# A change to a kernel

A Trainium2 kernel in raw Bass. Each change is traced through the code before it is run; then its result is given, and at the end why.

## The inputs

The reference program's inputs, by name, type and shape:

~~~text
x: float32 [12500, 64]
src: int32 [412500]
dst: int32 [412500]
edge_attr_64: float32 [412500, 64]
L1_gnn_u: float32 [1, 64]
L1_gnn_w1a: float32 [128, 64]
L1_gnn_b1a: float32 [64]
L1_gnn_w1b: float32 [64, 64]
L1_gnn_b1b: float32 [64]
L1_gnn_w2a: float32 [128, 64]
L1_gnn_b2a: float32 [64]
L1_gnn_w2b: float32 [64, 64]
L1_gnn_b2b: float32 [64]
~~~

## The kernel

This version passes the check below. Parts that the changes do not touch are left out, as marked.

~~~python
from contextlib import ExitStack
import concourse.bass as bass
from concourse import mybir
P = 128
TILE = 128
TILES = 8
RING = 4
WINDOW = 64
SPAN = 7
TPS = 18
WIDE = 96
GATHERED = 196
LAG = 3
BY_VECTOR = (3, 8, 13)
CHUNK = 7
# ... lines 16 to 23 left out
AX = mybir.AxisListType
RMAX = bass.bass_isa.ReduceOp.max
def gnn_kernel(nc, x, src, dst, src_c, dst_c, attr, w1a, b1a, w1b, b1b, w2a, b2a, w2b, b2b, out):
    n_nodes, D = out.shape
    NT = x.shape[0] // P
    NCH = NT // CHUNK
    NG = attr.shape[0]
    CW = CHUNK * P
    RW = CHUNK * D
    BANK = 512
    COLS = NT * P + WINDOW
# ... lines 35 to 40 left out
    NS = NC // TPS
    KEYS = SPAN * NT
    HK = KEYS // 2
# ... lines 44 to 48 left out
    with ExitStack() as ctx:
        def sb(name, shape, dt=F32):
            return ctx.enter_context(nc.sbuf_tensor(name, shape, dt))
        def sem(name):
            return ctx.enter_context(nc.semaphore(name))
        tables = [nc.dram_tensor(f"table{k}", [NT * P, D], F32).ap() for k in range(3)]
        psum = ctx.enter_context(nc.psum_tensor("psum", [P, 8 * BANK], F32))
        def bank(b, width=BANK):
            return psum[:, b * BANK:b * BANK + width]
# ... lines 58 to 62 left out
        ring = sb("ring", [P, RING, TILES, D])
# ... lines 64 to 82 left out
        x_rows = sb("x_rows", [P, NT, D])
        rows = sb("rows", [P, NT, D])
        arena = sb("arena", [P, COLS])
# ... lines 86 to 94 stand in the diff
        def in_thirds(n, partitions=P):
            used[0] += n
            assert used[0] <= NT * 3 * D // 2
            return thirds_f[0:partitions, used[0] - n:used[0]]
        src_i = in_thirds(NG * TILES).bitcast(I32)
        dst_t = in_thirds(NC)
# ... lines 101 to 116 stand in the diff
            return arena[:, at_[0] - n:at_[0]]
        dst_i = scratch(NG * TILES).bitcast(I32)
# ... lines 119 to 123 left out
        assert at_[0] <= COLS
        last, minus_first = span_all[:, 0:NG], span_all[:, NG:2 * NG]
# ... lines 126 to 138 stand in the diff
        src_loaded = sem("src_loaded")
        src_narrowed = sem("src_narrowed")
        weights_loaded = sem("weights_loaded")
        pool_consts = sem("pool_consts")
        consts = sem("consts")
# ... lines 144 to 151 stand in the diff
        firsts_spread = sem("firsts_spread")
        limits_reduced = sem("limits_reduced")
        src_c_loaded = sem("src_c_loaded")
        dst_c_loaded = sem("dst_c_loaded")
        x_again = sem("x_again")
        late_consts = sem("late_consts")
        split_step = [sem(f"split_step{k}") for k in range(2)]
        sweep_done = [sem(f"sweep_done{k}") for k in range(3)]
# ... lines 160 to 173 left out
        summed = [sem(f"summed{k}") for k in range(3)]
        attr_loaded = [sem(f"attr_loaded{r}") for r in range(RING)]
# ... lines 176 to 199 stand in the diff
                for r in range(RING):
                    body(n * RING + r, n, r)
            for r in range(NG % RING):
                body(NG // RING * RING + r, NG // RING, r)
        def over_chunks(eng, body):
# ... lines 205 to 210 stand in the diff
            before = eng.value_load(plan[0:1, bass.ds(g, 1), 2:3], min_val=0,
                                    max_val=NG * (n_nodes // WINDOW + 1))
            return first, count, before
        def tile_copied(eng, k, s, t):
            if t < 0:
                s, t = s - 1, t + TPS
            if t in BY_VECTOR:
                eng.wait_ge(copied_v[k], s * len(BY_VECTOR) + BY_VECTOR.index(t) + 2)
            else:
                eng.wait_ge(copied_a[k], s * len(ACT_TILES) + ACT_TILES.index(t) + 2)
        def sums_before(s):
            return s * 3 - 2 if not isinstance(s, int) or s > 1 else s + 1
# ... lines 223 to 245 left out
        def chunk_of(dram, c):
            return dram.rearrange("(c t p) d -> c p t d", p=P, t=CHUNK)[bass.ds(c, 1)]\
                .rearrange("c p t d -> (c p) t d")
        def rows_at(buffer, c):
            return buffer[:, bass.ds(c * CHUNK, CHUNK), :]
        def flat(buffer):
            return buffer[:].rearrange("p t d -> p (t d)")
        block = ctx.enter_context(nc.Block())
        @block.sync
        def _(sp):
            sp.dma_start(dst_i, dst).then_inc(dst_loaded, 16)
            sp.dma_start(x_rows[:], tiled(x)).then_inc(x_loaded, 16)
            sp.dma_start(dst_t.bitcast(I32), dst_c).then_inc(dst_c_loaded, 16)
            sp.dma_start(src_t, src_c).then_inc(src_c_loaded, 16)
            sp.dma_start(src_i, src).then_inc(src_loaded, 16)
# ... lines 261 to 285 stand in the diff
                    .then_inc(attr_loaded[r], 16)
# ... lines 287 to 295 stand in the diff
            if REST:
                sp.dma_start(out[FULL * P:n_nodes, :], rows[0:REST, FULL, :]).then_inc(stored, 16)
            sp.wait_ge(stored, 16 * (whole + (FULL > whole * CHUNK) + (REST > 0)))
        @block.gpsimd
        def _(pool):
            nc.gpsimd.memset(ident[:], 0.0).then_inc(pool_consts, 1)
            nc.gpsimd.memset(flat(src_all)[:, NG * TILES:], 0).then_inc(pool_consts, 1)
# ... lines 303 to 319 left out
            for k in range(3):
                pool.wait_ge(table_stored[k], 16 if k == 0 else 16 * NCH)
                def gather(g, n, r):
                    pool.wait_ge(indices_staged[k], g + 1)
                    pool.nop(nofuse=True)
                    for j in range(TILES):
                        pool.indirect_dma_start(
                            ring[:, r, j, :], None, tables[k],
                            bass.IndirectOffsetOnAxis(ap=staged[:, r, j:j + 1], axis=0),
                        ).then_inc(gathered[k][r], 16)
                def gather_some():
                    with pool.Fori(0, GATHERED // RING) as n:
# ... lines 332 to 334 left out
                    either(pool, gather_some, lambda: over_groups(pool, gather))
                else:
# ... lines 337 to 346 stand in the diff
                nc.scalar.copy(staged[:].rearrange("p r t -> p (r t)"), flat(src_all)[:, 0:RING * TILES])\
                    .then_inc(indices_staged[k], RING)
                def body(g, n, r):
                    act.wait_ge(slot_free[k], g + 3)
                    act.nop(nofuse=True)
                    nc.scalar.copy(staged[:, r, :],
                                   flat(src_all)[:, bass.ds((g + RING) * TILES, TILES)])\
                        .then_inc(indices_staged[k], 1)
                    if k == 2:
                        act.wait_ge(msg_used, g + 1)
                        nc.scalar.activation(
                            msg[:, r % 2, :, 0:D], pre[:, r % 2, :].rearrange("p (t d) -> p t d", d=D),
                            ACT.Relu).then_inc(msg_ready, 1)
# ... lines 360 to 372 left out
                def supertile(s, b, n):
                    stage_keys(s + 1, 1 - b)
                    for t in range(TPS):
                        if t in ACT_TILES:
# ... lines 377 to 379 left out
                            nc.scalar.copy(slot_counts(b, t), tile_counts(t)).then_inc(copied_a[k], 1)
                        if t == 2 and not (isinstance(s, int) and s == 0):
# ... lines 382 to 384 left out
                def narrow():
                    act.wait_ge(split_step[k], 7)
                    act.wait_ge(table_stored[k], 16 if k == 0 else 16 * NCH)
# ... lines 388 to 390 left out
                    over_late_groups(act, lambda g, n, r: stage_indices(g, r))
                if k < 2:
# ... lines 393 to 442 stand in the diff
                first, count, before = group_plan(pe, g)
                with pe.Fori(0, count) as v:
                    pe.wait_ge(hit_built[k], before + v + 1)
                    pe.wait_ge(summed[k], before + v + 1)
                    pe.nop(nofuse=True)
                    for j in range(TILES):
# ... lines 449 to 458 stand in the diff
            pe.wait_ge(plan_c_step, 1)
            for q in range(TPS):
                mm = pe.transpose(psum[0:NS, q * P:(q + 1) * P], dst_t[:, q * NS:(q + 1) * NS], ident[:])
            mm.then_inc(tiles_turned, 1)
            pe.wait_ge(plan_c_step, 4)
            for q in range(0, TPS, 4):
                cols = min(4, TPS - q) * NS
# ... lines 466 to 471 stand in the diff
                    pe.wait_ge(gathered[k][r], GROUP_LANDED * (n + 1))
                    scatter(k, g, ring[:, r], D)
                def place_group(g, n, r, sums_done):
# ... lines 475 to 477 left out
                    pe.nop(nofuse=True)
                    for j in range(TILES):
                        mm = pe.matmul(bank(6, WINDOW)[0:D, :], ring[:, r, j, :], hit[:, j, :],
                                       start=(j == 0), stop=(j == TILES - 1))
                    mm.then_inc(scattered[k], 1)
# ... lines 483 to 488 left out
                def apply(s, b, a, z):
# ... lines 490 to 494 left out
                    for c in range(a, z):
                        mm = pe.matmul(bank(4 + b, 3 * D), weights[:, :, c],
                                       thirds[:, c].rearrange("p a d -> p (a d)"),
                                       start=(c == 0), stop=(c == NT - 1))
                    if z == NT:
                        mm.then_inc(applied[k], 1)
                def supertile(s, b, n):
                    static = isinstance(s, int)
                    for t in range(TPS):
# ... lines 504 to 508 left out
                        for a in range(2):
                            mm = pe.matmul(bank(t % 2 * 2 + a, HK), low_ring[:, slot, :],
                                           key_ring[:, slot, a * HK:(a + 1) * HK], start=True, stop=True)
                        mm.then_inc(counted[k], 1)
# ... lines 513 to 521 left out
                def narrow():
                    pe.wait_ge(split_step[k], 7)
                    over_supertiles(pe, supertile)
                    total = sums_before(NS)
                    apply(NS - 1, 1, 0, NT)
                    place_supertile(NS - 2, total)
# ... lines 528 to 562 stand in the diff
                pe.wait_ge(slot_free[2], g + 1)
                for j in range(TILES // 2):
                    mm = pe.matmul(bank(r % 2)[:, j * P:(j + 1) * P],
                                   attr_ring[:, r, j * TILE:(j + 1) * TILE], w_attr[:], start=True, stop=True)
                mm.then_inc(multiplied, 1)
                pe.wait_ge(msg_ready, g + 3)
# ... lines 569 to 637 stand in the diff
            nc.vector.tensor_reduce(windows, dst_3, AX.X, ALU.min).then_inc(plan_step, 1)
            dve.wait_ge(plan_step, 2)
            nc.vector.tensor_scalar(span[:, NG:2 * NG], windows, -1.0, None, ALU.mult).then_inc(plan_step, 1)
# ... lines 641 to 643 left out
            turned = psum[0:NS, 0:TPS * P].rearrange("p (q e) -> p q e", e=P)
            nc.vector.tensor_reduce(col_min[0:NS, :], turned, AX.X, ALU.min).then_inc(plan_c_step, 1)
            nc.vector.tensor_reduce(col_max[0:NS, :], turned, AX.X, ALU.max).then_inc(plan_c_step, 1)
# ... lines 647 to 654 left out
            nc.vector.tensor_reduce(limits[0:NS, 0, 0:1], col_max[0:NS, :], AX.X, ALU.max).then_inc(plan_c_step, 1)
            dve.wait_ge(pool_consts, 9)
            nc.vector.tensor_tensor(col_b[:, 0:TPS], mask[:], number[:, 0:TPS], ALU.mult).then_inc(plan_c_step, 1)
            dve.wait_ge(plan_c_step, 7)
            nc.vector.tensor_reduce(part_no[:], col_b[:, 0:TPS], AX.X, ALU.add).then_inc(plan_c_step, 1)
            dve.wait_ge(plan_c_step, 8)
            nc.vector.tensor_scalar(part_no[:], part_no[:], -float(SPAN), None, ALU.mult).then_inc(plan_c_step, 1)
            dve.wait_ge(plan_c_step, 9)
            nc.vector.tensor_tensor(part_no[:], part_no[:], tick_i[:], ALU.add).then_inc(plan_c_step, 1)
# ... lines 664 to 671 left out
            nc.vector.tensor_tensor(dst_t, dst_t, first_t, ALU.subtract).then_inc(plan_c_step, 1)
# ... lines 673 to 681 left out
            nc.vector.scalar_tensor_tensor(out=keys_high, in0=dst_t.rearrange("p (s t) -> p s t", t=TPS),
                                           scalar=float(NT), in1=src_t.rearrange("p (s t) -> p s t", t=TPS),
                                           op0=ALU.mult, op1=ALU.add).then_inc(plan_c_step, 1)
# ... lines 685 to 690 left out
            nc.vector.tensor_reduce(slot_node[:], work[:, NC:2 * NC].rearrange("p (s t) -> p s t", t=TPS),
                                    AX.X, ALU.add).then_inc(plan_c_step, 1)
# ... lines 693 to 708 left out
            nc.vector.tensor_tensor(dst_rel[:], dst_3, minus_first.unsqueeze(2).to_broadcast([P, NG, TILES]),
                                    ALU.add).then_inc(plan_step, 1)
            nc.vector.tensor_tensor(windows_i, last, minus_first, ALU.add).then_inc(plan_step, 1)
# ... lines 712 to 737 left out
            def split(k):
                rest = work.rearrange("p (t d) -> p t d", d=D)
                step = split_step[k]
                dve.wait_ge(src_narrowed, 1)
                nc.vector.tensor_copy(thirds[:, :, 0, :], rows[:]).then_inc(step, 1)
                dve.wait_ge(step, 1)
                nc.vector.tensor_tensor(rest, rows[:], thirds[:, :, 0, :], ALU.subtract).then_inc(step, 1)
                dve.wait_ge(step, 2)
                nc.vector.tensor_copy(thirds[:, :, 1, :], rest).then_inc(step, 1)
                dve.wait_ge(step, 3)
                nc.vector.tensor_tensor(rest, rest, thirds[:, :, 1, :], ALU.subtract).then_inc(step, 1)
                dve.wait_ge(step, 4)
                nc.vector.tensor_copy(thirds[:, :, 2, :], rest).then_inc(step, 1)
                dve.wait_ge(step, 5)
                dve.wait_ge(table_stored[k], 16 if k == 0 else 16 * NCH)
                for b in range(2):
                    nc.vector.memset(counts[b][:, TPS * KEYS:P * NT], 0.0).then_inc(step, 1)
            def sweep(k):
# ... lines 756 to 769 left out
                def body(g, n, r):
                    first, count, before = group_plan(dve, g)
                    if k == 2:
                        dve.wait_ge(multiplied, g + 1 + RING)
                        dve.wait_ge(gathered[2][r], GROUP_LANDED * (n + 1))
                        dve.wait_ge(msg_ready, g + 1)
                        nc.vector.tensor_tensor(pre[:, r % 2, :], bank(r % 2),
                                                ring[:, r].rearrange("p t d -> p (t d)"), ALU.add)\
                            .then_inc(slot_free[2], 1)
                    dve.wait_ge(rel_step[k], before + g + 1)
                    dve.nop(nofuse=True)
                    nc.vector.tensor_copy(rel_now[:], dst_rel[:, bass.ds(g, 1), :].rearrange("p g t -> p (g t)"))\
                        .then_inc(rel_step[k], 1)
                    with dve.Fori(0, count) as v:
                        dve.wait_ge(rel_step[k], before + g + v + 2)
                        mark_hits(rel_now[:])
                        dve.wait_ge(hit_built[k], before + v + 1)
                        nc.vector.tensor_scalar(rel_now[:], rel_now[:], -float(WINDOW), None, ALU.add)\
                            .then_inc(rel_step[k], 1)
                        window = window_at(first + v * WINDOW, WINDOW)
                        dve.wait_ge(scattered[k], before + v + 1)
                        dve.wait_ge(summed[k], before + v + 1)
                        dve.nop(nofuse=True)
                        nc.vector.tensor_tensor(window, window, bank(2, WINDOW)[0:width, :], ALU.add)\
                            .then_inc(summed[k], 1)
                    nc.vector.memset(tick[:, 0:1], 0.0).then_inc(slot_free[k] if k < 2 else msg_used, 1)
# ... lines 796 to 805 left out
                def add_parts(s, b):
                    dve.wait_ge(applied[k], s + 1)
                    dve.nop(nofuse=True)
                    nc.vector.tensor_reduce(parts[:], bank(4 + b, 3 * D).rearrange("p (a d) -> p d a", a=3),
                                            AX.X, ALU.add).then_inc(parts_ready[k], 1)
# ... lines 811 to 820 left out
                def supertile(s, b, n):
                    static = isinstance(s, int)
                    dve.wait_ge(keys_staged[k], s + 1)
                    done = sums_before(s)
                    for t in range(TPS):
# ... lines 826 to 840 left out
                        if t == 2 and not (static and s == 0):
                            sum_group(s * 2 - 1, done)
                            done = done + 1
                        if t == 4:
                            mark_group(s * 2)
                        if t == 7 and not (static and s < 2):
                            sum_supertile(s - 2, done)
                            done = done + 1
                        if t == 11:
                            sum_group(s * 2, done)
                            done = done + 1
# ... lines 852 to 856 left out
                def narrow():
                    dve.sem_inc(copied_a[k], 1)
                    dve.sem_inc(copied_v[k], 1)
# ... lines 860 to 867 left out
                if k < 2:
                    either(dve, narrow, lambda: over_groups(dve, body))
# ... lines 870 to 929 stand in the diff
    import concourse.bacc as _bacc
# ... lines 931 to 934 left out
    node_rows = -(-n_nodes // (P * CHUNK)) * P * CHUNK
# ... lines 936 to 963 left out
~~~

## The check

Each version is built for the chip and then run in the instruction-level simulator with its race detector on. The run must end, and the outputs must be finite and agree with the reference within bounds. A version can fail by a data race, a semaphore race, a deadlock, NaN or inf, wrong values, a read of memory that it has not written, or a refusal by the build. The simulator fills memory that was never written with NaN and refuses most reads of bytes that still belong to an earlier tile.

## Change 1, to the kernel above

~~~diff
--- before.py
+++ after.py
@@ -86,9 +86,7 @@
         thirds = sb("thirds", [P, NT, 3, D], BF16)
         col_a = sb("col_a", [P, NT])
         col_b = sb("col_b", [P, NT])
-        stage_t = sb("stage_t", [D, 2, CW])
-        inv_count = stage_t[:, 0, :]
-        mean_t = stage_t[:, 1, :]
+        stage_t = sb("stage_t", [D + 1, 2, CW])
         counts = [flat_[:].rearrange("p t d -> p (t d)").bitcast(BF16) for flat_ in (rows, x_rows)]
         thirds_f = thirds[:].rearrange("p t a d -> p (t a d)").bitcast(F32)
         used = [0]
@@ -101,16 +99,21 @@
         src_t = in_thirds(NC).bitcast(I32)
         first_t = in_thirds(NC)
         used[0] = 0
+        table_rows = in_thirds(NT * D).rearrange("p (t d) -> p t d", d=D)
+        stage_r = in_thirds(2 * RW).rearrange("p (b e) -> p b e", b=2)
+        h_t = in_thirds(CW, D + 1)
+        hid_t = h_t
+        used[0] = 0
         attr_ring = in_thirds(RING * TILES // 2 * TILE).rearrange("p (r e) -> p r e", r=RING)
         pre = in_thirds(2 * TILES * D).rearrange("p (b e) -> p b e", b=2)
         msg = in_thirds(2 * TILES * (D + 1)).rearrange("p (b t d) -> p b t d", b=2, t=TILES)
-        stage_r = in_thirds(2 * RW).rearrange("p (b e) -> p b e", b=2)
-        h_t = in_thirds(CW, D)
-        hid_t = in_thirds(CW, D + 1)
         sums = arena[0:D + 1, :]
         work = arena[:, 0:NT * D]
         LIMITS = 24 + -(-TPS // 4)
-        table_rows = arena[:, NT * D:2 * NT * D]
+        ring_flat = ring[:].rearrange("p r t d -> p (r t d)")
+        centred = [ring_flat[:, b * RW:(b + 1) * RW].rearrange("p (t d) -> p t d", d=D) for b in range(2)]
+        squares = [ring_flat[:, (2 + b) * RW:(3 + b) * RW].rearrange("p (t d) -> p t d", d=D) for b in range(2)]
+        col_n = sb("col_n", [P, 2, 4, CHUNK])
         at_ = [NT * D]
         def scratch(n):
             at_[0] += n
@@ -126,13 +129,11 @@
         ident = sb("ident", [P, P])
         eps = sb("eps", [P, 1])
         w_attr = sb("w_attr", [P, 2 * D])
-        w_node = sb("w_node", [D, D])
-        b1a_all = sb("b1a_all", [P, D])
+        w_node = sb("w_node", [D + 1, 2 * D])
         w1b_b = sb("w1b_b", [D + 1, D])
-        count_all = sb("count_all", [D + 1, D])
-        w2a_h = sb("w2a_h", [D, D])
+        w1b_t = sb("w1b_t", [D, D + 1])
         w2a_m = sb("w2a_m", [D, D])
-        b2a_col = sb("b2a_col", [D, 1])
+        w_sums = sb("w_sums", [D + 1, D + 1])
         w2b_b = sb("w2b_b", [D + 1, D])
         dst_loaded = sem("dst_loaded")
         x_loaded = sem("x_loaded")
@@ -144,8 +145,8 @@
         plan_step = sem("plan_step")
         spans_reduced = sem("spans_reduced")
         plan_ready = sem("plan_ready")
-        norm_step = [sem(f"norm_step{k}") for k in range(2)]
-        std_ready = [sem(f"std_ready{k}") for k in range(2)]
+        norm_step = sem("norm_step")
+        std_ready = sem("std_ready")
         table_stored = [sem(f"table_stored{k}") for k in range(3)]
         plan_c_step = sem("plan_c_step")
         tiles_turned = sem("tiles_turned")
@@ -176,24 +177,31 @@
         multiplied = sem("multiplied")
         msg_ready = sem("msg_ready")
         msg_used = sem("msg_used")
-        sums_staged = [sem(f"sums_staged{k}") for k in range(2)]
-        sums_turned = [sem(f"sums_turned{k}") for k in range(2)]
-        sums_taken = [sem(f"sums_taken{k}") for k in range(2)]
-        h_staged = sem("h_staged")
-        h_turned = sem("h_turned")
-        h_copied = sem("h_copied")
-        projected = sem("projected")
-        biased = sem("biased")
+        sums_staged = sem("sums_staged")
+        sums_turned = sem("sums_turned")
+        sums_taken = sem("sums_taken")
+        m_staged = sem("m_staged")
+        m_turned = sem("m_turned")
+        m_centred = sem("m_centred")
+        m_squared = sem("m_squared")
+        m_summed = sem("m_summed")
+        m_deviation = sem("m_deviation")
+        m_h = sem("m_h")
+        m_h_turned = sem("m_h_turned")
+        m_h_copied = sem("m_h_copied")
+        m_projected = sem("m_projected")
+        m_table = sem("m_table")
+        m_hidden = sem("m_hidden")
         l_staged = sem("l_staged")
-        l_means = sem("l_means")
-        l_count = sem("l_count")
+        l_product = sem("l_product")
         l_mean = sem("l_mean")
+        l_relu = sem("l_relu")
         l_turned = sem("l_turned")
         l_copied = sem("l_copied")
-        l_hidden = sem("l_hidden")
-        l_relu = sem("l_relu")
         l_out = sem("l_out")
         l_rows = sem("l_rows")
+        weights_made = sem("weights_made")
+        weights_step = sem("weights_step")
         stored = sem("stored")
         def over_groups(eng, body):
             with eng.Fori(0, NG // RING) as n:
@@ -205,6 +213,21 @@
             with eng.Fori(0, NCH // 2) as n:
                 for b in range(2):
                     body(n * 2 + b, b)
+        def over_steps(eng, step):
+            for i in range(2):
+                step(i, i)
+            with eng.Fori(1, NCH // 2 - 1) as n:
+                for b in range(2):
+                    step(n * 2 + b, b)
+            for i in range(NCH - 2, NCH + 2):
+                step(i, i % 2)
+        def chunk_in(i, c):
+            return not isinstance(i, int) or 0 <= c < NCH
+        def after(eng, done, count):
+            if not isinstance(count, int) or count > 0:
+                eng.wait_ge(done, count)
+        def projected():
+            return bank(4, CW).rearrange("p (t e) -> p t e", t=CHUNK)
         def group_plan(eng, g):
             first = eng.value_load(plan[0:1, bass.ds(g, 1), 0:1], min_val=0, max_val=n_nodes)
             count = eng.value_load(plan[0:1, bass.ds(g, 1), 1:2], min_val=1, max_val=n_nodes // WINDOW + 1)
@@ -261,25 +284,24 @@
             sp.wait_ge(consts, 1)
             for here, there in (
                 (w_attr[0:D, 0:D], w1a[D:2 * D, :]), (w_attr[D:2 * D, D:2 * D], w1a[D:2 * D, :]),
-                (w_node[:], w1a[0:D, :]), (b1a_all[:], b1a.rearrange("(a d) -> a d", a=1).to_broadcast([P, D])),
+                (w_node[0:D, 0:D], w1a[0:D, :]), (w_node[D:D + 1, 0:D], b1a.rearrange("(a d) -> a d", a=1)),
+                (w_node[0:D, D:2 * D], w2a[0:D, :]), (w_node[D:D + 1, D:2 * D], b2a.rearrange("(a d) -> a d", a=1)),
                 (w1b_b[0:D, :], w1b), (w1b_b[D:D + 1, :], b1b.rearrange("(a d) -> a d", a=1)),
-                (w2a_h[:], w2a[0:D, :]), (w2a_m[:], w2a[D:2 * D, :]),
-                (b2a_col[:], b2a.rearrange("(d a) -> d a", a=1)),
+                (w2a_m[:], w2a[D:2 * D, :]),
                 (w2b_b[0:D, :], w2b), (w2b_b[D:D + 1, :], b2b.rearrange("(a d) -> a d", a=1)),
             ):
                 sp.dma_start(here, there).then_inc(weights_loaded, 16)
-            sp.wait_ge(norm_step[0], 6)
+            sp.wait_ge(norm_step, 6)
             sp.dma_start(tiled(tables[0]), rows[:]).then_inc(table_stored[0], 16)
             with sp.Fori(0, NCH) as c:
-                sp.wait_ge(sums_taken[0], c + 3)
+                sp.wait_ge(sums_taken, c + 3)
                 sp.dma_start(chunk_of(tables[1], c), rows_at(rows, c)).then_inc(table_stored[1], 16)
             sp.wait_ge(sweep_done[1], 1)
             sp.dma_start(x_rows[:], tiled(x)).then_inc(x_again, 16)
             with sp.Fori(0, NCH) as c:
-                sp.wait_ge(biased, c + 3)
-                sp.dma_start(chunk_of(tables[2], c),
-                             rows_at(table_rows.rearrange("p (t d) -> p t d", d=D), c))\
-                    .then_inc(table_stored[2], 16)
+                sp.wait_ge(m_table, c + 1)
+                sp.dma_start(chunk_of(tables[2], c), rows_at(table_rows, c)).then_inc(table_stored[2], 16)
+            sp.wait_ge(table_stored[2], 16 * NCH)
             def load_attr(g, n, r):
                 sp.wait_ge(multiplied, g + 1)
                 sp.dma_start(attr_ring[:, r, :], attr[bass.ds(g, 1)].rearrange("g p e -> (g p) e"))\
@@ -287,9 +309,9 @@
             over_groups(sp, load_attr)
             whole = FULL // CHUNK
             with sp.Fori(0, whole) as c:
-                sp.wait_ge(l_rows, c + 2)
+                sp.wait_ge(l_rows, c + 1)
                 sp.dma_start(chunk_of(out[0:whole * CHUNK * P, :], c), rows_at(rows, c)).then_inc(stored, 16)
-            sp.wait_ge(l_rows, NCH + 1)
+            sp.wait_ge(l_rows, NCH)
             if FULL > whole * CHUNK:
                 sp.dma_start(tiled(out[whole * CHUNK * P:FULL * P, :]), rows[:, whole * CHUNK:FULL, :])\
                     .then_inc(stored, 16)
@@ -337,10 +359,10 @@
                     over_groups(pool, gather)
         @block.scalar
         def _(act):
-            def deviation(k):
-                act.wait_ge(norm_step[k], 5)
+            def deviation():
+                act.wait_ge(norm_step, 5)
                 nc.scalar.activation(col_b[:], col_a[:], ACT.Sqrt, bias=eps[:], scale=1.0 / D)\
-                    .then_inc(std_ready[k], 1)
+                    .then_inc(std_ready, 1)
             def sweep(k):
                 if k:
                     act.wait_ge(sweep_done[k - 1], 1)
@@ -393,50 +415,64 @@
                     either(act, narrow, lambda: over_groups(act, body))
                 else:
                     over_groups(act, body)
-            def stage_sums(k):
-                act.wait_ge(sweep_done[k], 1)
-                def body(c, b):
-                    act.wait_ge(sums_turned[k], c + 1)
+            def stage_sums(c, b):
+                act.wait_ge(sums_turned, c + 1)
+                act.nop(nofuse=True)
+                nc.scalar.activation(stage_t[0:D, b, :], sums[0:D, bass.ds(c * CW, CW)],
+                                     ACT.Relu).then_inc(sums_staged, 1)
+            def norm_and_project(i, b):
+                if chunk_in(i, i - 1):
+                    act.wait_ge(m_centred, i * 4)
+                    nc.scalar.activation(squares[1 - b], centred[1 - b], ACT.Square).then_inc(m_squared, 1)
+                if chunk_in(i, i - 2):
+                    act.wait_ge(m_h_turned, i - 1)
+                    after(act, m_projected, i - 2)
+                    nc.scalar.copy(h_t[0:D, :], bank(2, CW)[0:D, :]).then_inc(m_h_copied, 1)
+                if chunk_in(i, i + 1):
+                    stage_x(i + 1, 1 - b)
+                if chunk_in(i, i - 1):
+                    act.wait_ge(m_summed, i)
+                    nc.scalar.activation(col_n[:, 1 - b, 3, :], col_n[:, 1 - b, 2, :], ACT.Sqrt, bias=eps[:],
+                                         scale=1.0 / D).then_inc(m_deviation, 1)
+                if chunk_in(i, i - 2):
+                    act.wait_ge(m_projected, i - 1)
                     act.nop(nofuse=True)
-                    nc.scalar.activation(stage_t[:, b, :], sums[0:D, bass.ds(c * CW, CW)],
-                                         ACT.Relu if k == 0 else ACT.Copy).then_inc(sums_staged[k], 1)
-                over_chunks(act, body)
+                    nc.scalar.copy(rows_at(table_rows, i - 2), projected()[:, :, 0:D]).then_inc(m_table, 1)
+            def stage_x(c, b):
+                after(act, m_turned, c - 1)
+                act.nop(nofuse=True)
+                nc.scalar.copy(stage_t[0:D, b, :], sums[0:D, bass.ds(c * CW, CW)]).then_inc(m_staged, 1)
             act.wait_ge(consts, 2)
-            deviation(0)
+            deviation()
             act.wait_ge(src_loaded, 16)
             act.wait_ge(pool_consts, 9)
             nc.scalar.copy(flat(src_all)[:, 0:NG * TILES], src_i).then_inc(src_narrowed, 1)
             act.wait_ge(src_narrowed, 1)
             act.wait_ge(plan_ready, 1)
             sweep(0)
-            stage_sums(0)
+            act.wait_ge(sweep_done[0], 1)
+            over_chunks(act, stage_sums)
             sweep(1)
-            stage_sums(1)
-            deviation(1)
-            act.wait_ge(norm_step[1], 6)
-            def stage_h(c, b):
-                act.wait_ge(h_turned, c + 1)
-                act.nop(nofuse=True)
-                nc.scalar.copy(stage_r[:, b, :], flat(rows)[:, bass.ds(c * RW, RW)]).then_inc(h_staged, 1)
-                act.wait_ge(h_turned, c + 3)
-                act.wait_ge(projected, c + 1)
-                nc.scalar.copy(h_t[:], psum[0:D, 0:CW]).then_inc(h_copied, 1)
-            over_chunks(act, stage_h)
+            act.wait_ge(sweep_done[1], 1)
+            stage_x(0, 0)
+            over_steps(act, norm_and_project)
             act.sem_inc(msg_ready, 2)
+            act.wait_ge(late_consts, 2)
             sweep(2)
             act.wait_ge(sweep_done[2], 1)
-            def layer(c, b):
-                act.wait_ge(l_turned, c + 1)
-                act.nop(nofuse=True)
-                nc.scalar.copy(stage_r[:, b, :], flat(rows)[:, bass.ds(c * RW, RW)]).then_inc(l_staged, 1)
-                act.wait_ge(l_turned, c + 3)
-                act.wait_ge(l_hidden, c + 1)
-                nc.scalar.copy(h_t[:], bank(4, CW)[0:D, :]).then_inc(l_copied, 1)
-                act.wait_ge(l_hidden, c + 2)
-                act.wait_ge(l_out, c + 1)
-                nc.scalar.activation(hid_t[0:D, :], bank(6, CW)[0:D, :], ACT.Relu, bias=b2a_col[:])\
-                    .then_inc(l_relu, 1)
-            over_chunks(act, layer)
+            def layer(i, b):
+                if chunk_in(i, i):
+                    after(act, l_product, i - 1)
+                    act.nop(nofuse=True)
+                    nc.scalar.copy(stage_t[:, b, :], sums[:, bass.ds(i * CW, CW)]).then_inc(l_staged, 1)
+                if chunk_in(i, i - 2):
+                    act.wait_ge(l_turned, i - 1)
+                    after(act, l_out, i - 2)
+                    nc.scalar.copy(hid_t[0:D, :], bank(2, CW)[0:D, :]).then_inc(l_copied, 1)
+                if chunk_in(i, i - 1):
+                    act.wait_ge(l_mean, i * 4)
+                    nc.scalar.activation(stage_r[:, 1 - b, :], stage_r[:, 1 - b, :], ACT.Relu).then_inc(l_relu, 1)
+            over_steps(act, layer)
         @block.tensor
         def _(pe):
             def scatter(k, g, values, width):
@@ -449,10 +485,6 @@
                         mm = pe.matmul(bank(2, WINDOW)[0:width, :], values[:, j, 0:width], hit[:, j, :],
                                        start=(j == 0), stop=(j == TILES - 1))
                     mm.then_inc(scattered[k], 1)
-            def by_banks(matmul):
-                for a in range(0, CW, BANK):
-                    mm = matmul(a, min(CW, a + BANK))
-                return mm
             pe.wait_ge(weights_loaded, 16 * 11)
             pe.wait_ge(pool_consts, 9)
             pe.wait_ge(consts, 2)
@@ -466,6 +498,9 @@
                 mm = pe.matmul(bank(q // 4, cols), ones[0:NS, :], first_t[0:NS, q * NS:q * NS + cols],
                                start=True, stop=True)
             mm.then_inc(firsts_spread, 1)
+            pe.transpose(bank(6)[0:D, 0:D + 1], w1b_b[:], ident[0:D + 1, 0:D + 1]).then_inc(weights_made, 1)
+            pe.wait_ge(weights_step, 1)
+            pe.matmul(bank(7)[0:D + 1, 0:D], w1b_t[:], w2a_m[:], start=True, stop=True).then_inc(weights_made, 1)
             pe.wait_ge(plan_ready, 1)
             for k in range(2):
                 def sum_rows(g, n, r):
@@ -528,35 +563,52 @@
                     place_supertile(NS - 1, total + 2)
                     over_late_groups(pe, lambda g, n, r: place_group(g, n, r, g - 2 * NS + total + 3))
                 either(pe, narrow, lambda: over_groups(pe, sum_rows))
-                pe.sem_inc(sums_turned[k], 2)
+                if k == 1:
+                    break
+                pe.sem_inc(sums_turned, 2)
                 def turn(c, b):
-                    pe.wait_ge(sums_staged[k], c + 1)
-                    pe.wait_ge(sums_taken[k], c + 1)
+                    pe.wait_ge(sums_staged, c + 1)
+                    pe.wait_ge(sums_taken, c + 1)
                     pe.nop(nofuse=True)
                     for t in range(CHUNK):
-                        mm = pe.transpose(bank(b)[:, t * D:(t + 1) * D], stage_t[:, b, t * P:(t + 1) * P],
+                        mm = pe.transpose(bank(b)[:, t * D:(t + 1) * D], stage_t[0:D, b, t * P:(t + 1) * P],
                                           ident[0:D, 0:D])
-                    mm.then_inc(sums_turned[k], 1)
+                    mm.then_inc(sums_turned, 1)
                 over_chunks(pe, turn)
-            pe.sem_inc(h_turned, 2)
-            pe.sem_inc(projected, 1)
-            pe.sem_inc(h_copied, 1)
-            def project(c, b):
-                pe.wait_ge(h_staged, c + 1)
-                pe.wait_ge(h_copied, c + 1)
+            def turn_x(c, b):
+                pe.wait_ge(m_staged, c + 1)
+                if not isinstance(c, int) or c >= 2:
+                    pe.wait_ge(m_centred, c * 4 - 7)
                 pe.nop(nofuse=True)
                 for t in range(CHUNK):
-                    mm = pe.transpose(psum[0:D, t * P:(t + 1) * P], stage_r[:, b, t * D:(t + 1) * D], ident[:])
-                mm.then_inc(h_turned, 1)
-                pe.wait_ge(h_copied, c + 2)
-                pe.wait_ge(biased, c + 1)
-                pe.nop(nofuse=True)
-                for t in range(CHUNK):
-                    mm = pe.matmul(bank(2 + b)[:, t * D:(t + 1) * D], h_t[:, t * P:(t + 1) * P], w_node[:],
-                                   start=True, stop=True)
-                mm.then_inc(projected, 1)
-            over_chunks(pe, project)
+                    mm = pe.transpose(bank(b)[:, t * D:(t + 1) * D], stage_t[0:D, b, t * P:(t + 1) * P],
+                                      ident[0:D, 0:D])
+                mm.then_inc(m_turned, 1)
+            def norm_and_project(i, b):
+                if chunk_in(i, i - 2):
+                    pe.wait_ge(m_h_copied, i - 1)
+                    after(pe, m_table, i - 2)
+                    after(pe, m_hidden, i - 2)
+                    pe.nop(nofuse=True)
+                    for t in range(CHUNK):
+                        mm = pe.matmul(projected()[:, t, :], h_t[:, t * P:(t + 1) * P], w_node[:],
+                                       start=True, stop=True)
+                    mm.then_inc(m_projected, 1)
+                if chunk_in(i, i + 1):
+                    turn_x(i + 1, 1 - b)
+                if chunk_in(i, i - 1):
+                    pe.wait_ge(m_h, i * 2)
+                    after(pe, m_h_copied, i - 1)
+                    pe.nop(nofuse=True)
+                    for t in range(CHUNK):
+                        mm = pe.transpose(bank(2, CW)[0:D, t * P:(t + 1) * P],
+                                          stage_r[:, 1 - b, t * D:(t + 1) * D], ident[:])
+                    mm.then_inc(m_h_turned, 1)
+            pe.wait_ge(sweep_done[1], 1)
             pe.wait_ge(late_consts, 1)
+            turn_x(0, 0)
+            over_steps(pe, norm_and_project)
+            pe.wait_ge(late_consts, 2)
             pe.sem_inc(multiplied, RING)
             def messages(g, n, r):
                 pe.wait_ge(attr_loaded[r], 16 * (n + 1))
@@ -569,69 +621,65 @@
                 scatter(2, g, msg[:, r % 2], D + 1)
             over_groups(pe, messages)
             pe.wait_ge(sweep_done[2], 1)
-            pe.sem_inc(l_turned, 2)
-            pe.sem_inc(l_hidden, 1)
-            pe.sem_inc(l_out, 1)
-            def layer(c, b):
-                pe.wait_ge(l_rows, c + 1)
-                pe.nop(nofuse=True)
-                by_banks(lambda a, z: pe.matmul(psum[0:D, a:z], w1b_b[:], sums[:, bass.ds(c * CW + a, z - a)],
-                                                start=True, stop=True))
-                by_banks(lambda a, z: pe.matmul(psum[0:D, 2 * BANK + a:2 * BANK + z], count_all[:],
-                                                sums[:, bass.ds(c * CW + a, z - a)],
-                                                start=True, stop=True)).then_inc(l_means, 1)
-                pe.wait_ge(l_staged, c + 1)
-                pe.wait_ge(l_copied, c + 1)
-                pe.nop(nofuse=True)
-                for t in range(CHUNK):
-                    mm = pe.transpose(bank(4, CW)[0:D, t * P:(t + 1) * P], stage_r[:, b, t * D:(t + 1) * D],
-                                      ident[:])
-                mm.then_inc(l_turned, 1)
-                pe.wait_ge(l_copied, c + 2)
-                pe.wait_ge(l_relu, c + 1)
-                pe.nop(nofuse=True)
-                by_banks(lambda a, z: pe.matmul(psum[0:D, 6 * BANK + a:6 * BANK + z], w2a_h[:], h_t[:, a:z],
-                                                start=True, stop=False))
-                pe.wait_ge(l_mean, c + 2)
-                pe.nop(nofuse=True)
-                by_banks(lambda a, z: pe.matmul(psum[0:D, 6 * BANK + a:6 * BANK + z], w2a_m[:], mean_t[:, a:z],
-                                                start=False, stop=True)).then_inc(l_hidden, 1)
-                pe.wait_ge(l_relu, c + 2)
-                pe.nop(nofuse=True)
-                for t in range(CHUNK):
-                    mm = pe.matmul(bank(0)[:, t * D:(t + 1) * D], hid_t[:, t * P:(t + 1) * P], w2b_b[:],
-                                   start=True, stop=True)
-                mm.then_inc(l_out, 1)
-            over_chunks(pe, layer)
+            def layer(i, b):
+                if chunk_in(i, i):
+                    pe.wait_ge(l_staged, i + 1)
+                    if not isinstance(i, int) or i >= 2:
+                        pe.wait_ge(l_mean, i * 4 - 5)
+                    pe.nop(nofuse=True)
+                    for t in range(CHUNK):
+                        mm = pe.matmul(bank(b)[:, t * (D + 1):(t + 1) * (D + 1)],
+                                       stage_t[:, b, t * P:(t + 1) * P], w_sums[:], start=True, stop=True)
+                    mm.then_inc(l_product, 1)
+                if chunk_in(i, i - 2):
+                    pe.wait_ge(l_copied, i - 1)
+                    if isinstance(i, int):
+                        after(pe, l_rows, i - 3)
+                    else:
+                        pe.wait_ge(l_mean, i * 4)
+                    pe.nop(nofuse=True)
+                    for t in range(CHUNK):
+                        mm = pe.matmul(bank(4 + b)[:, t * D:(t + 1) * D], hid_t[:, t * P:(t + 1) * P], w2b_b[:],
+                                       start=True, stop=True)
+                    mm.then_inc(l_out, 1)
+                if chunk_in(i, i - 1):
+                    pe.wait_ge(l_relu, i)
+                    after(pe, l_copied, i - 1)
+                    pe.nop(nofuse=True)
+                    for t in range(CHUNK):
+                        mm = pe.transpose(bank(2, CW)[0:D, t * P:(t + 1) * P],
+                                          stage_r[:, 1 - b, t * D:(t + 1) * D], ident[:])
+                    mm.then_inc(l_turned, 1)
+            over_steps(pe, layer)
         @block.vector
         def _(dve):
-            def norm(k):
+            def norm():
                 rows3 = work.rearrange("p (t d) -> p t d", d=D)
                 def spread(col):
                     return col[:].unsqueeze(2).to_broadcast([P, NT, D])
-                nc.vector.tensor_reduce(col_a[:], x_rows[:], AX.X, ALU.add).then_inc(norm_step[k], 1)
-                dve.wait_ge(norm_step[k], 1)
-                nc.vector.tensor_scalar(col_b[:], col_a[:], 1.0 / D, None, ALU.mult).then_inc(norm_step[k], 1)
-                dve.wait_ge(norm_step[k], 2)
+                nc.vector.tensor_reduce(col_a[:], x_rows[:], AX.X, ALU.add).then_inc(norm_step, 1)
+                dve.wait_ge(norm_step, 1)
+                nc.vector.tensor_scalar(col_b[:], col_a[:], 1.0 / D, None, ALU.mult).then_inc(norm_step, 1)
+                dve.wait_ge(norm_step, 2)
                 nc.vector.tensor_tensor(rows3, x_rows[:], spread(col_b), ALU.subtract)\
-                    .then_inc(norm_step[k], 1)
-                dve.wait_ge(norm_step[k], 3)
-                nc.vector.tensor_tensor(flat(rows), work, work, ALU.mult).then_inc(norm_step[k], 1)
-                dve.wait_ge(norm_step[k], 4)
-                nc.vector.tensor_reduce(col_a[:], rows[:], AX.X, ALU.add).then_inc(norm_step[k], 1)
-                dve.wait_ge(std_ready[k], 1)
-                nc.vector.reciprocal(col_a[:], col_b[:]).then_inc(std_ready[k], 1)
-                dve.wait_ge(std_ready[k], 2)
+                    .then_inc(norm_step, 1)
+                dve.wait_ge(norm_step, 3)
+                nc.vector.tensor_tensor(flat(rows), work, work, ALU.mult).then_inc(norm_step, 1)
+                dve.wait_ge(norm_step, 4)
+                nc.vector.tensor_reduce(col_a[:], rows[:], AX.X, ALU.add).then_inc(norm_step, 1)
+                dve.wait_ge(std_ready, 1)
+                nc.vector.reciprocal(col_a[:], col_b[:]).then_inc(std_ready, 1)
+                dve.wait_ge(std_ready, 2)
                 nc.vector.scalar_tensor_tensor(out=rows[:], in0=rows3, scalar=0.0, in1=spread(col_a),
-                                               op0=ALU.max, op1=ALU.mult).then_inc(norm_step[k], 1)
+                                               op0=ALU.max, op1=ALU.mult).then_inc(norm_step, 1)
             nc.vector.memset(w_attr[:], 0.0).then_inc(consts, 1)
             nc.vector.memset(eps[:], EPS)
-            nc.vector.memset(count_all[0:D, :], 0.0)
-            nc.vector.memset(count_all[D:D + 1, :], 1.0)
+            nc.vector.memset(w_sums[0:D, D:D + 1], 0.0)
+            nc.vector.memset(w_sums[D:D + 1, D:D + 1], 1.0)
             nc.vector.memset(limits[:, 0], 0.0)
             nc.vector.memset(ones[:], 1.0).then_inc(consts, 1)
             dve.wait_ge(x_loaded, 16)
-            norm(0)
+            norm()
             dst_3 = dst_i.rearrange("p (g t) -> p g t", t=TILES)
             dve.wait_ge(dst_loaded, 16)
             nc.vector.tensor_reduce(span[:, 0:NG], dst_3, AX.X, ALU.max).then_inc(plan_step, 1)
@@ -870,60 +918,92 @@
                 else:
                     over_groups(dve, body)
                 nc.vector.memset(tick[:, 1 + k:2 + k], 0.0).then_inc(sweep_done[k], 1)
-            for k in range(2):
-                if k:
-                    dve.wait_ge(sums_staged[0], NCH)
-                    dve.wait_ge(sums_taken[0], NCH + 2)
-                split(k)
-                dve.wait_ge(split_step[k], 7)
-                sweep(k)
-                if k:
-                    dve.wait_ge(x_again, 16)
-                dve.sem_inc(sums_taken[k], 2)
-                def take(c, b):
-                    dve.wait_ge(sums_turned[k], c + 3)
+            dve.wait_ge(weights_made, 1)
+            nc.vector.tensor_copy(w1b_t[:], bank(6)[0:D, 0:D + 1]).then_inc(weights_step, 1)
+            dve.wait_ge(weights_made, 2)
+            nc.vector.tensor_copy(w_sums[:, 0:D], bank(7)[0:D + 1, 0:D]).then_inc(weights_step, 1)
+            split(0)
+            dve.wait_ge(split_step[0], 7)
+            sweep(0)
+            dve.sem_inc(sums_taken, 2)
+            def take(c, b):
+                dve.wait_ge(sums_turned, c + 3)
+                dve.nop(nofuse=True)
+                nc.vector.tensor_copy(rows_at(rows, c), bank(b, RW).rearrange("p (t d) -> p t d", d=D))\
+                    .then_inc(sums_taken, 1)
+            over_chunks(dve, take)
+            dve.wait_ge(sums_staged, NCH)
+            dve.wait_ge(sums_taken, NCH + 2)
+            split(1)
+            dve.wait_ge(split_step[1], 7)
+            sweep(1)
+            nc.vector.memset(h_t[D:D + 1, :], 1.0).then_inc(late_consts, 1)
+            dve.wait_ge(x_again, 16)
+            def norm_and_project(i, b):
+                def spread(col):
+                    return col.unsqueeze(2).to_broadcast([P, CHUNK, D])
+                if chunk_in(i, i - 1):
+                    dve.wait_ge(m_squared, i)
+                    nc.vector.tensor_reduce(col_n[:, 1 - b, 2, :], squares[1 - b], AX.X, ALU.add)\
+                        .then_inc(m_summed, 1)
+                if chunk_in(i, i):
+                    x_now = rows_at(x_rows, i)
+                    dve.wait_ge(m_turned, i + 1)
                     dve.nop(nofuse=True)
-                    turned = bank(b, RW).rearrange("p (t d) -> p t d", d=D)
-                    if k == 0:
-                        nc.vector.tensor_copy(rows_at(rows, c), turned).then_inc(sums_taken[0], 1)
-                    else:
-                        nc.vector.tensor_tensor(rows_at(x_rows, c), rows_at(x_rows, c), turned, ALU.add)\
-                            .then_inc(sums_taken[1], 1)
-                over_chunks(dve, take)
-            dve.wait_ge(sums_taken[1], NCH + 2)
-            dve.wait_ge(table_stored[1], 16 * NCH)
-            norm(1)
-            dve.sem_inc(biased, 2)
-            nc.vector.memset(hid_t[D:D + 1, :], 1.0)
+                    nc.vector.tensor_tensor(x_now, x_now, bank(b, RW).rearrange("p (t d) -> p t d", d=D),
+                                            ALU.add).then_inc(m_centred, 1)
+                    dve.wait_ge(m_centred, i * 4 + 1)
+                    dve.nop(nofuse=True)
+                    nc.vector.tensor_reduce(col_n[:, b, 0, :], x_now, AX.X, ALU.add).then_inc(m_centred, 1)
+                    dve.wait_ge(m_centred, i * 4 + 2)
+                    nc.vector.tensor_scalar(col_n[:, b, 1, :], col_n[:, b, 0, :], 1.0 / D, None, ALU.mult)\
+                        .then_inc(m_centred, 1)
+                    dve.wait_ge(m_centred, i * 4 + 3)
+                    dve.nop(nofuse=True)
+                    nc.vector.tensor_tensor(centred[b], x_now, spread(col_n[:, b, 1, :]), ALU.subtract)\
+                        .then_inc(m_centred, 1)
+                if chunk_in(i, i - 1):
+                    dve.wait_ge(m_deviation, i)
+                    nc.vector.reciprocal(col_n[:, 1 - b, 3, :], col_n[:, 1 - b, 3, :]).then_inc(m_h, 1)
+                    dve.wait_ge(m_h, i * 2 - 1)
+                    nc.vector.scalar_tensor_tensor(
+                        out=stage_r[:, 1 - b, :].rearrange("p (t d) -> p t d", d=D), in0=centred[1 - b],
+                        scalar=0.0, in1=spread(col_n[:, 1 - b, 3, :]), op0=ALU.max, op1=ALU.mult)\
+                        .then_inc(m_h, 1)
+                if chunk_in(i, i - 2):
+                    dve.wait_ge(m_projected, i - 1)
+                    dve.wait_ge(m_table, i - 1)
+                    dve.nop(nofuse=True)
+                    nc.vector.tensor_copy(rows_at(rows, i - 2), projected()[:, :, D:2 * D]).then_inc(m_hidden, 1)
+            over_steps(dve, norm_and_project)
+            dve.wait_ge(table_stored[2], 16 * NCH)
             nc.vector.memset(msg[:, :, :, D:D + 1], 1.0).then_inc(late_consts, 1)
-            def bias(c, b):
-                dve.wait_ge(projected, c + 2)
-                dve.nop(nofuse=True)
-                nc.vector.tensor_tensor(rows_at(table_rows.rearrange("p (t d) -> p t d", d=D), c),
-                                        bank(2 + b, RW).rearrange("p (t d) -> p t d", d=D),
-                                        b1a_all[:].unsqueeze(1).to_broadcast([P, CHUNK, D]), ALU.add)\
-                    .then_inc(biased, 1)
-            over_chunks(dve, bias)
-            dve.wait_ge(table_stored[2], 16 * NCH)
             sweep(2)
-            dve.sem_inc(l_mean, 1)
-            dve.sem_inc(l_rows, 1)
-            dve.sem_inc(l_relu, 1)
-            dve.sem_inc(l_copied, 1)
-            def layer(c, b):
-                dve.wait_ge(l_means, c + 1)
-                dve.wait_ge(l_hidden, c + 1)
-                nc.vector.tensor_scalar(inv_count, psum[0:D, 2 * BANK:2 * BANK + CW], 1.0, None, ALU.max)\
-                    .then_inc(l_count, 1)
-                dve.wait_ge(l_count, c * 2 + 1)
-                nc.vector.reciprocal(inv_count, inv_count).then_inc(l_count, 1)
-                dve.wait_ge(l_count, c * 2 + 2)
-                nc.vector.tensor_tensor(mean_t, psum[0:D, 0:CW], inv_count, ALU.mult).then_inc(l_mean, 1)
-                dve.wait_ge(l_out, c + 2)
-                dve.nop(nofuse=True)
-                nc.vector.tensor_tensor(rows_at(rows, c), bank(0, RW).rearrange("p (t d) -> p t d", d=D),
-                                        rows_at(x_rows, c), ALU.add).then_inc(l_rows, 1)
-            over_chunks(dve, layer)
+            def layer(i, b):
+                if chunk_in(i, i):
+                    product = bank(b, CHUNK * (D + 1)).rearrange("p (t d) -> p t d", d=D + 1)
+                    here = stage_r[:, b, :].rearrange("p (t d) -> p t d", d=D)
+                    dve.wait_ge(l_product, i + 1)
+                    if not isinstance(i, int) or i >= 2:
+                        dve.wait_ge(l_turned, i - 1)
+                    dve.nop(nofuse=True)
+                    nc.vector.tensor_scalar(col_n[:, b, 0, :], product[:, :, D], 1.0, None, ALU.max)\
+                        .then_inc(l_mean, 1)
+                    dve.wait_ge(l_mean, i * 4 + 1)
+                    nc.vector.reciprocal(col_n[:, b, 1, :], col_n[:, b, 0, :]).then_inc(l_mean, 1)
+                    dve.wait_ge(l_mean, i * 4 + 2)
+                    nc.vector.tensor_tensor(here, product[:, :, 0:D],
+                                            col_n[:, b, 1, :].unsqueeze(2).to_broadcast([P, CHUNK, D]),
+                                            ALU.mult).then_inc(l_mean, 1)
+                    dve.wait_ge(l_mean, i * 4 + 3)
+                    dve.nop(nofuse=True)
+                    nc.vector.tensor_tensor(here, here, rows_at(rows, i), ALU.add).then_inc(l_mean, 1)
+                if chunk_in(i, i - 2):
+                    dve.wait_ge(l_out, i - 1)
+                    dve.nop(nofuse=True)
+                    nc.vector.tensor_tensor(rows_at(rows, i - 2), bank(4 + b, RW).rearrange("p (t d) -> p t d", d=D),
+                                            rows_at(x_rows, i - 2), ALU.add).then_inc(l_rows, 1)
+            over_steps(dve, layer)
 def kernel(x, src, dst, edge_attr_64, L1_gnn_u, L1_gnn_w1a, L1_gnn_b1a, L1_gnn_w1b, L1_gnn_b1b,
            L1_gnn_w2a, L1_gnn_b2a, L1_gnn_w2b, L1_gnn_b2b):
     import numpy as _np
~~~

### Trace

1. Hunks in order.
- stage_t grows to D+1 partitions; inv_count and mean_t go.
- table_rows, stage_r, h_t (D+1 partitions, hid_t is the same bytes) move into a new thirds layout; centred and squares alias ring; col_n is new.
- w_node becomes [D+1, 2D]; w1b_t and w_sums are new; b1a_all, count_all, w2a_h, b2a_col go.
- norm_step, std_ready, sums_* become single; m_*, l_product, weights_* are new.
- over_steps, chunk_in, after, projected (banks 4, 5) are new.
- SP: weight loads, table 2 stores, l_rows counts.
- ACT, PE, DVE: the second norm, the projection and the last layer become three-stage pipelines; PE and DVE form w_sums through banks 6 and 7.

2. Thirds space. D is 64, as two D blocks fill w_attr's 128 partitions, so RW = 448 and CW = 896. The old second layout took 2048+1024+1040+896+896+896 = 6800 ≤ 96·NT, so NT ≥ 71. The new first layout needs 64·NT+896+896, which fits from NT = 56. attr_ring, pre and msg end at 4112, below 64·71 = 4544. They therefore overlay only table_rows, and stage_r and h_t survive sweep 2, including the ones row of h_t. The ring aliases need 4·448 = 1792 of 4·8·64 = 2048 columns. Other SBUF growth is a few hundred bytes.

3. Weights. The SP list has 2 + 4 + 2 + 1 + 2 = 11 loads, which matches `weights_loaded, 16 * 11`. The transpose takes w1b_b [65,64] to bank 6 [64,65]. DVE copies it and raises weights_step to 1; PE then multiplies into bank 7 [65,64]; DVE copies that to w_sums[:, 0:D]. Column D is memset to 0 with a 1 at row D, starting at partition 64. Could PE and DVE block each other? PE issues its first weights_made before waiting for weights_step, and DVE needs nothing else from PE there. The visible plan products occupy banks 0 to 4. PE's sweep 0 comes after DVE's split (narrow) or hit_built, so bank 7 has been read.

4. Does the algebra hold? product column D is the count; columns 0:D are (sums·w1b + count·b1b)·w2a_m. Dividing by max(count,1) and adding rows = h·w2a_h + b2a gives the old hidden value. ReLU, w2b with its bias row and x_rows follow. The table half of w_node carries b1a in row D against the ones row. Values agree.

5. Sweep 1 to the new norm. PE breaks at k = 1, and the old sums_*[1] waits vanish on all engines together. ACT, PE and SP wait for `sweep_done[1]`; DVE waits for x_again. DVE writes h_t's ones row after sweep(1), and PE waits late_consts 1. Visible uses of ring, thirds and rows from sweep 1 lie behind sweep_done; the gather_some tail is left out and is not guessed at.

6. over_steps trips, with NCH = 12 as an example: static 0 and 1, loop n = 1..4 giving 2..9, static 10..13. Dynamic i has i-2 ≥ 0 and i+1 ≤ 10. Parity agrees everywhere as NCH is even for over_chunks.

7. Norm pipeline, i = 0. ACT stages chunk 0, then in the step chunk 1 (`after(act, m_turned, 0)` emits nothing). PE turns 0, then 1 with m_staged 2. DVE waits m_turned 1 and raises m_centred to 4. i = 1: ACT squares chunk 0 at m_centred 4; DVE reduces at m_squared 1, then centres chunk 1. ACT stages chunk 2 at m_turned 1 and takes Sqrt at m_summed 1. DVE raises m_h to 1 and 2; PE turns chunk 2 at m_centred 1, then h of chunk 0 at m_h 2.

8. i = 2: ACT copies h_t at m_h_turned 1; PE projects at m_h_copied 1; ACT takes the table half and raises m_table 1; DVE then takes the other half after both m_projected 1 and m_table 1. Middle i = 6: PE's projection needs m_h_copied 5 (same step, issued before ACT's blocking waits on DVE), m_table 4 and m_hidden 4 (step 5). Turning chunk 7 needs m_centred 21, the first increment of chunk 5. i = 13: only chunk 11 is projected, with m_table 11 and m_hidden 11. Each wait points to an earlier step or to an earlier part of the same one, so there is no cycle.

9. Overwrites there. squares: ACT waited for m_summed two steps before. stage_r of chunk i-1 replaces chunk i-3's; is PE through with it? DVE waited `m_projected` for chunk i-3 at the end of step i-1, which lies after its transpose and h copy. centred: DVE waited m_squared for the old chunk; its own later read is covered by DVE's m_centred 4i+1..3 waits, on instructions issued after that read and before the overwrite. col_n[3]: m_h_turned i-1 covers it. Banks 4 and 5 have ACT and DVE readers, ordered by the m_table wait; PE waits for both. Banks 2 and 3 are guarded by m_h_copied. The Trainium skill's PSUM page requires separation by bank and quadrant, and this satisfies it.

10. Operands. Each projected tile is 128 columns, four to a bank, so none crosses a bank; product is 7·65 = 455 ≤ 512. DVE takes at most one PSUM input per instruction. Same-engine read-after-write pairs carry waits: m_centred 4i+1..3, m_h 2i-1, l_mean 4i+1..3. m_squared i transitively covers centred for the last read.

11. Entry to sweep 2. DVE waits table_stored[2] for 16·NCH before msg's memset; SP waits for the same before attr; ACT and PE wait late_consts 2; Pool's gather waits for the table. Completed table stores imply every m_table, hence all stage_x reads of sums and all centred reads are over. The last m_hidden precedes late_consts 2 on DVE.

12. Last layer. PE's product waits l_mean 4i-5, the third increment of chunk i-2, its final bank read. stage_t is guarded by l_product i-1; hid_t by l_out i-2; stage_r by l_turned i-1. Suspicion: dynamic `pe.wait_ge(l_mean, i * 4)` stands in for l_rows i-3. Chunk i-4's add is at the end of DVE step i-2, and l_mean 4i ends step i-1 after several semaphore-chained DVE instructions; the Trainium skill's VectorE page has the next op start only once the pipe empties. It closes. No cycle: DVE step i-1 needs only l_product i and l_turned i-2.

13. Stores: l_rows starts at 0 now, and SP's c+1 and NCH match. rows(i-2) is overwritten two steps after its value was read. Semaphores m_*, l_* each have one incrementing engine.

14. Forecast: no fault found. The riskiest new access is the output matmul into bank 4+b under the substitute wait, closed by `pe.wait_ge(l_mean, i * 4)` behind DVE's queue order; next is ring reuse, closed by the table_stored wait. The version is expected to pass.

Verdict before the run: it passes the check (chance of passing: 84 in 100).

### Result

The version passed the check.

## Why change 1 passed

A near version failed with a data race:

~~~text
PsumBankConflict: PSUM bank conflict (core 0): PE WRITE(psum) and the earlier DVE READ(psum) both use PSUM bank 4, partitions 0-31, and nothing orders them: the earlier instruction is DVE instruction #11153 and engine PE is only synchronized with DVE instructions through #11152.
Prior Instruction I-10307 : DVE TensorTensor out=[dt.float32@rows_set:R[DVE_tmp_10318][[6272, 128], [1, 448]]] in=[dt.float32@psum_set+2048:[[4096, 128], [1, 448]], dt.float32@x_rows_set:R[DVE_tmp_10316][[6272, 128], [1, 448]]] op=AluOpType.add  update:S[l_rows]++1
[cut]
~~~

From that version to this one:

~~~diff
--- before.py
+++ after.py
@@ -637,5 +637,5 @@
                         after(pe, l_rows, i - 3)
                     else:
-                        pe.wait_ge(l_mean, i * 4 - 4)
+                        pe.wait_ge(l_mean, i * 4)
                     pe.nop(nofuse=True)
                     for t in range(CHUNK):
~~~

The tightest place is the layer's output matmul into `bank(4 + b)`. At step i PE overwrites the bank of chunk i-4, which DVE reads in the `l_rows` add at the end of its step i-2.

In DVE order, chunk i-2's four `l_mean` increments end at 4i-4; the `l_rows` add of chunk i-4 follows; then chunk i-1's increments run from 4i-3 to 4i. The near version's `pe.wait_ge(l_mean, i * 4 - 4)` is met by the instruction just before that add. Its message shows exactly this: PE is synchronized through DVE #11152, while the read of bank 4 is #11153, an add updating `l_rows` from `psum_set+2048`, column 2048 = 4 × 512.

`pe.wait_ge(l_mean, i * 4)` waits for an instruction behind the add, on an engine the Trainium skill's PSUM page calls strict FIFO. Static steps wait directly through `after(pe, l_rows, i - 3)`. It cannot deadlock: DVE reaches 4i with l_product i, l_turned i-2 and, for the add of chunk i-4, l_out i-3, all from earlier PE steps.

The rule is that engines sharing a bank and quadrant must be ordered. It comes from the PSUM page, and the message applies it. The passing run covers the simulator; the chip is not run.

The trace in hindsight. The forecast was right, and step 12 decided it by finding the substitute wait.

Step 12 errs in "l_mean 4i ends step i-1": the `l_rows` add of chunk i-3 still follows, on the other bank. For the same reason its "needs only l_product i and l_turned i-2" is false of the whole of DVE step i-1, whose add also waits for l_out i-2; that comes from PE step i-1, so there is still no cycle. Its "only once the pipe empties" drops the VectorE page's qualification that a next op that is not held starts earlier; FIFO order and the waits between the chained `l_mean` instructions carry the argument.

Step 8 errs in "issued before ACT's blocking waits on DVE": ACT's step 6 opens with `act.wait_ge(m_centred, i * 4)`, value 24, before the h_t copy. That is chunk 5's last increment, from DVE step 5, so there is still no cycle.

Step 5 left the unseen gather_some tail open; the pass settles it for the simulator.

To carry over. When a wait on one semaphore stands in for another in a pipelined loop, write out the producer's instruction order and check that the awaited count belongs to an engine instruction (not a nop or `sem_inc`) after the last read of the reused PSUM bank, not the one just before it.
